# A change to a kernel

A Trainium2 kernel in raw Bass. Each change is traced through the code before it is run; then its result is given, and at the end why.

## The inputs

From the reference program:

~~~python
kernel_name = 'mk_prb_d2_jaxref_r4_2d12f4'
~~~

The reference program's inputs, by name, type and shape:

~~~text
L0_attn_x: float32 [1, 2048, 512]
L0_attn_Wqkv: float32 [512, 1536]
L0_attn_bqkv: float32 [1536]
L0_attn_Wo: float32 [512, 512]
L0_attn_bo: float32 [512]
L0_ffn_Wg: float32 [2, 512]
L0_ffn_W0a: float32 [1024, 512]
L0_ffn_b0a: float32 [1024]
L0_ffn_W0b: float32 [512, 1024]
L0_ffn_b0b: float32 [512]
L0_ffn_W1a: float32 [1024, 512]
L0_ffn_b1a: float32 [1024]
L0_ffn_W1b: float32 [512, 1024]
L0_ffn_b1b: float32 [512]
L1_attn_log_decay: float32 [16]
L1_attn_Wq: float32 [512, 512]
L1_attn_Wk: float32 [512, 512]
L1_attn_Wv: float32 [512, 512]
L1_attn_Wo: float32 [512, 512]
L1_attn_Wg1: float32 [512, 32]
L1_attn_Wg2: float32 [32, 512]
L1_attn_norm_w: float32 [512]
L1_ffn_w1: float32 [1408, 512]
L1_ffn_w2: float32 [1408, 512]
L1_ffn_w3: float32 [512, 1408]
~~~

## The kernel

This version passes the check below. Parts that the changes do not touch are left out, as marked.

~~~python
from contextlib import ExitStack
import numpy as np
import concourse.bass as bass
from concourse import mybir
F32 = mybir.dt.float32
F32R = mybir.dt.float32r
BF16 = mybir.dt.bfloat16
U32, I32 = mybir.dt.uint32, mybir.dt.int32
ALU = mybir.AluOpType
ACT = mybir.ActivationFunctionType
AX = mybir.AxisListType
P = 128
T = 2048
D = 512
KT = D // P
CH = 512
NCH = T // CH
NH = 16
HD = D // NH
HPG = P // HD
TT = CH // P
QT = T // P
NT = QT + 1
FH = 1024
# ... lines 25 to 27 left out
LN_EPS = 1e-5
NEG = -1e30
class Stage:
    def __init__(self, nc, name):
        self.nc, self.name, self.stack, self.sems = nc, name, ExitStack(), []
    def __enter__(self):
        return self
    def __exit__(self, *a):
        self.stack.__exit__(*a)
        self.nc.clear_and_free_semaphores(self.sems)
        self.nc.all_engine_barrier()
    def sb(self, name, shape, dt=F32):
        return self.stack.enter_context(self.nc.sbuf_tensor(f"{self.name}_{name}", shape, dt))
    def ps(self, name, shape):
        return self.stack.enter_context(self.nc.psum_tensor(f"{self.name}_{name}", shape, F32))
    def sem(self, name):
        self.sems.append(self.nc.alloc_semaphore(f"{self.name}_{name}"))
        return self.sems[-1]
    def block(self):
        return self.stack.enter_context(self.nc.Block())
class Chain:
    def __init__(self, eng, sem, base):
        self.eng, self.sem, self.base, self.n = eng, sem, base, 0
# ... lines 51 to 61 left out
def feat(ap):
    return ap.rearrange("(k p) t -> p k t", p=P)
def tok(ap, c):
    return ap[:, :, bass.ds(c * CH, CH)]
def some_rows(ap, c):
    return ap[bass.ds(c * CH, CH), :].rearrange("(t p) d -> p t d", p=P)
def rows_of(ap, c):
    return ap[c * CH:(c + 1) * CH, :].rearrange("(t p) d -> p t d", p=P)
class WeightSplit:
    def __init__(self, st, width, pieces, depth=4, stage=None):
        if stage is None:
            stage = [st.sb(f"wstage{i}", [P, width])[:] for i in range(depth)]
        self.pieces, self.stage, self.depth = pieces, stage, len(stage)
        self.loaded = [st.sem(f"w_loaded{i}") for i in range(self.depth)]
        self.hi_done = st.sem("w_hi_done")
        self.lo_done = st.sem("w_lo_done")
    def load(self, eng, j):
        src, hi, lo = self.pieces[j]
        if j >= self.depth:
            eng.wait_ge(self.lo_done, j - self.depth + 1)
        eng.dma_start(self.stage[j % self.depth][:, 0:src.shape[-1]], src).then_inc(self.loaded[j % self.depth], 16)
    def load_all(self, eng):
        for j in range(len(self.pieces)):
            self.load(eng, j)
    def hi(self, act, j):
        src, hi, lo = self.pieces[j]
        act.wait_ge(self.loaded[j % self.depth], 16 * (j // self.depth + 1))
        act.activation(hi, self.stage[j % self.depth][:, 0:src.shape[-1]], ACT.Copy).then_inc(self.hi_done, 1)
# ... lines 90 to 93 left out
        src, hi, lo = self.pieces[j]
# ... lines 95 to 97 left out
    def lo_all(self, eng):
        for j in range(len(self.pieces)):
            self.lo(eng, j)
    def wait(self, pe, n=None):
        pe.wait_ge(self.lo_done, len(self.pieces) if n is None else n)
# ... lines 103 to 105 left out
    def __init__(self, st, weights):
        self.weights = weights
        self.raw = [st.sb(f"q_raw{i}", [P, self.WIDTH]) for i in range(2)]
        self.below, self.above = st.sb("q_below", [P, self.WIDTH]), st.sb("q_above", [P, self.WIDTH])
        self.out = st.sb("q_out", [P, self.WIDTH], F32R)
        self.total, self.thr = st.sb("q_total", [P, P]), st.sb("q_thr", [P, 2])
        self.loaded = [st.sem(f"q_loaded{i}") for i in range(2)]
        self.summed, self.moved, self.thr_set = st.sem("q_summed"), st.sem("q_moved"), st.sem("q_thr_set")
        self.cut, self.made, self.stored = st.sem("q_cut"), st.sem("q_made"), st.sem("q_stored")
    def run(self, pool):
        pieces = [0, 0]
# ... lines 117 to 132 left out
        def load(src, k):
            pool.dma_start(self.raw[k % 2][:], pieces_of(src)[k]).then_inc(self.loaded[k % 2], 16)
            pieces[k % 2] += 1
        for j, (w_d, q_d, sums_d) in enumerate(self.weights):
# ... lines 137 to 182 left out
    pe.matmul(out, wh, xh, start=first, stop=False)
    pe.matmul(out, wh, xl, start=False, stop=False)
    return pe.matmul(out, wl, xh, start=False, stop=last)
# ... lines 186 to 195 left out
    def __init__(self, st, x, xh, xl, ident, turned_out, eps, raw=None):
        self.raw = x if raw is None else raw
        self.x, self.xh, self.xl, self.ident, self.out, self.eps = x, xh, xl, ident, turned_out, eps
# ... lines 199 to 203 left out
        self.normed, self.turned = st.sem("ln_normed"), st.sem("ln_turned")
        self.xh_ready, self.xl_ready = st.sem("ln_xh_ready"), st.sem("ln_xl_ready")
    def stats(self, dve, c, arrived):
        for t in range(TT):
            arrived(t)
            if t == 0 and c:
                dve.wait_ge(self.counted, c * TT)
            dve.bn_stats(self.halves[:, t, :], self.raw[c % 2][:, t, :]).then_inc(self.halved, 1)
        for t in range(TT):
            dve.wait_ge(self.halved, c * TT + t + 1)
            dve.bn_aggr(self.mv[c % 2][:, t, :], self.halves[:, t, :]).then_inc(self.counted, 1)
    def take_root(self, act, c):
        act.wait_ge(self.counted, (c + 1) * TT)
        if c:
            act.wait_ge(self.newton, c * self.LINKS)
        act.activation(self.root[:], self.mv[c % 2][:, :, 1], ACT.Sqrt, bias=self.eps[:, 0:1]).then_inc(self.root_ready, 1)
# ... lines 220 to 229 left out
    def turn(self, pe, c):
        if c:
            pe.wait_ge(self.xl_ready, c * KT)
        for t in range(TT):
            pe.wait_ge(self.normed, c * TT + t + 1)
            for k in range(KT):
                ins = pe.transpose(self.out[:, k, t * P:(t + 1) * P], self.x[c % 2][:, t, k * P:(k + 1) * P], self.ident)
                if t == TT - 1:
                    ins.then_inc(self.turned, 1)
    def high(self, act, c, k):
        act.wait_ge(self.turned, c * KT + k + 1)
        act.activation(self.xh[c % 2][:, k, :], self.out[:, k, :], ACT.Copy).then_inc(self.xh_ready, 1)
    def low(self, dve, c, k):
        dve.wait_ge(self.xh_ready, c * KT + k + 1)
        dve.tensor_tensor(self.xl[c % 2][:, k, :], self.out[:, k, :], self.xh[c % 2][:, k, :].bitcast(F32),
                          ALU.subtract).then_inc(self.xl_ready, 1)
def normed_qkv_stage(nc, w_d, bqk_d, bv_d, x_d, cst_d, wg_d, diff, xn_d, qh_d, ql_d, kh_d, kl_d, v_d, alibi):
    NQK, NP = 2 * KT, 2 * KT + TT
    STATS_AT, ROOT_AT, NORM_AT, GATES_AT, TURN_AT, HIGH_AT, LOW_AT = 0, 1, 2, 4, 5, 6, 7
    with Stage(nc, "qkv") as st:
        wh, wl = st.sb("wh", [P, KT, 3 * D], F32R), st.sb("wl", [P, KT, 3 * D], F32R)
        thirds = [(slice(j * D, (j + 1) * D), k) for j in range(3) for k in range(KT)]
        ws = WeightSplit(st, D, [(w_d[k * P:(k + 1) * P, s], wh[:, k, s], wl[:, k, s]) for s, k in thirds], len(thirds))
        bqk, bv = st.sb("bqk", [P, NQK]), st.sb("bv", [P, D])
        ident, eps = st.sb("ident", [P, P]), st.sb("eps", [P, 1])
        x = [st.sb(f"x{i}", [P, TT, D]) for i in range(2)]
        xh = [st.sb(f"xh{i}", [P, KT, CH], F32R) for i in range(2)]
        xl = [st.sb(f"xl{i}", [P, KT, CH], F32R) for i in range(2)]
# ... lines 258 to 260 left out
        hi, lo = st.sb("hi", [P, 4, CH], F32R), st.sb("lo", [P, 4, CH], F32R)
# ... lines 262 to 265 left out
        turned = st.ps("turned", [P, KT, CH])
        b_in, ident_in, eps_set = st.sem("b_in"), st.sem("ident_in"), st.sem("eps_set")
        first_in = [st.sem(f"first_in{t}") for t in range(TT)]
        x_in = [st.sem(f"x_in{i}") for i in range(2)]
        made, taken = st.sem("made"), st.sem("taken")
# ... lines 271 to 274 left out
        norm = TokenNorm(st, x, xh, xl, ident[:], turned, eps)
        block = st.block()
        @block.sync
        def _(sp):
            def load_x(c):
                if c >= 2:
                    sp.wait_ge(norm.turned, (c - 1) * KT)
                    sp.wait_ge(gated, (c - 1) * TT)
                    sp.wait_ge(xn_stored[c % 2], 16)
                sp.dma_start(x[c % 2][:], rows_of(x_d, c)).then_inc(x_in[c % 2], 16)
# ... lines 285 to 363 left out
            def first_tile(t):
                dve.wait_ge(first_in[t], 16)
            def chunk_in(c):
                return lambda t: dve.wait_ge(x_in[c % 2], ((c + 1) // 2) * 16) if t == 0 else None
            def low(n):
                dve.wait_ge(hi_ready, n + 1)
                dve.tensor_tensor(lo[:, n % 4, :], full[:, n % 4, :], hi[:, n % 4, :].bitcast(F32),
                                  ALU.subtract).then_inc(lo_ready, 1)
# ... lines 372 to 418 left out
        def _(pool):
            ws.lo_all(pool)
            for j, (src, dst) in enumerate(alibi):
                rows = rounded[0:src.shape[0], :]
# ... lines 423 to 428 left out
QROWS, SROWS, KROWS = 3 * HD, 3 * HD + 4, 3 * HD + 6
# ... lines 430 to 443 left out
class Route:
    def __init__(self, st):
        self.diff = st.sb("diff", [P, QT])
        self.idx, self.take = st.sb("idx", [P, NT], U32), st.sb("take", [P, NT], U32)
        self.f0, self.f1, self.expert = st.sb("f0", [P, NT]), st.sb("f1", [P, NT]), st.sb("expert", [P, NT], I32)
class Router:
    PAD, PARTS = 16, 5
    def __init__(self, st, rt, room, cst_d, ids_d, dump_d, idx_d, out):
        self.rt, self.cst_d, self.ids_d, self.dump_d, self.idx_d, self.out = rt, cst_d, ids_d, dump_d, idx_d, out
# ... lines 453 to 467 left out
    def load(self, eng):
        eng.dma_start(self.cst, self.cst_d).then_inc(self.cst_in, 16)
        eng.dma_start(self.ids[:], self.ids_d).then_inc(self.ids_in, 16)
    def count(self, dve):
# ... lines 472 to 520 left out
def attention_stage(nc, cst_d, aq_d, ak_d, qh_d, ql_d, kh_d, kl_d, v_d, att_d, sum_d, rt, route_d, w, ahead, ternary):
    with Stage(nc, "att") as st:
        cst = st.sb("cst", [P, 3, P])
        ident = st.sb("ident", [P, P], BF16)
# ... lines 525 to 531 left out
        turned = st.sb("turned", [P, P])
        split = turned[:, 0:2 * 2 * TT].rearrange("p (a h t) -> p a h t", a=2, h=2)
        rows = [st.sb(f"rows{i}", [2 * 2 * TT, P], F32R) for i in range(2)]
# ... lines 535 to 539 left out
        first_in = [st.sem(f"first_in{c}") for c in range(NCH)]
# ... lines 541 to 546 left out
        block = st.block()
# ... lines 548 to 551 left out
        ws = WeightSplit(st, FH, ahead, 2)
# ... lines 553 to 563 left out
        def _(sp):
            def load_queries(p, t, arrived):
                q, rows = qs[p % 2], slice(p * 2 * HD, (p + 1) * 2 * HD)
# ... lines 567 to 571 left out
            def load_keys(p, t, arrived):
                k, rows = ks[p % 2], slice(p * 2 * HD, (p + 1) * 2 * HD)
# ... lines 574 to 578 left out
            early, late, whole = slice(0, T - CH), slice(T - CH, T), slice(0, T)
# ... lines 580 to 612 left out
        def _(pe):
# ... lines 614 to 629 left out
            def turn(n, v):
                pe.wait_ge(max_step, (n + 1) * MAX_LINKS)
                if v:
                    pe.wait_ge(unit_taken, 2 * min(v, NG) - 1)
                pe.transpose(unit[:, 0, 0:P], turned[:], cst[:, 0, :]).then_inc(rows_made, 1)
# ... lines 635 to 697 left out
        def _(act):
# ... lines 699 to 704 left out
            def max_rows(n):
                p, c = divmod(n, NCH)
                act.wait_ge(rows_ready, n + 1)
                for part in range(2):
                    for h in range(2):
                        r = (part * 2 + h) * TT
                        dst = qs[p % 2][SROWS + part:SROWS + part + 1, h, c * CH:(c + 1) * CH]
# ... lines 712 to 779 left out
        def _(pool):
            pool.wait_ge(exped, 1)
            router.store(pool)
            for j in range(len(ahead)):
                ws.load(pool, j)
                if j:
                    ws.lo(pool, j - 1)
            ws.lo(pool, len(ahead) - 1)
            quantizer.run(pool)
def attention_constants():
# ... lines 790 to 792 left out
    hi = (slope.view(np.uint32) & np.uint32(0xFFFFF000)).view(np.float32)
# ... lines 794 to 799 left out
class ExpertWeights:
    def __init__(self, st, up_d, down_d, wo_d):
# ... lines 802 to 804 left out
        def pieces(e):
# ... lines 806 to 813 left out
def projection_stage(nc, w, rt, xg, ident, spread_d, cst_d, xn_d, x_d, att_d, sum_d, out_d):
# ... lines 815 to 817 left out
    with Stage(nc, "proj") as st:
# ... lines 819 to 824 left out
        ws = WeightSplit(st, FH, w.second, 3)
        at_in, x_in = ([st.sem(f"{n}{i}") for i in range(2)] for n in ("at_in", "x_in"))
        cleared, sum_in, spread_in, ident_in = st.sem("cleared"), st.sem("sum_in"), st.sem("spread_in"), st.sem("ident_in")
        inverted, widened, scaled = st.sem("inverted"), st.sem("widened"), st.sem("scaled")
        hi_ready, lo_ready = st.sem("hi_ready"), st.sem("lo_ready")
        made, added, stored = st.sem("made"), st.sem("added"), [st.sem(f"stored{i}") for i in range(2)]
        clamped, gathered = st.sem("clamped"), st.sem("gathered")
        block = st.block()
# ... lines 833 to 838 left out
        def _(sp):
# ... lines 840 to 854 left out
            sp.dma_start(ident[:], cst_d[:, 0, :]).then_inc(ident_in, 16)
            for n in range(NHC):
# ... lines 857 to 859 left out
                sp.dma_start(half_rows(out_d, n), y_half(n)).then_inc(stored[n % 2], 16)
# ... lines 861 to 864 left out
            sp.wait_ge(ident_in, 16)
        @block.tensor
        def _(pe):
# ... lines 868 to 879 left out
            for n in range(NHC):
                pe.wait_ge(lo_ready, n + 1)
                for t in range(PER):
# ... lines 883 to 889 left out
                    last.then_inc(made, 1)
# ... lines 891 to 893 left out
        def _(act):
# ... lines 895 to 897 left out
            for n in range(NHC):
                act.wait_ge(scaled, n + 1)
                if n >= 2:
                    act.wait_ge(made, (n - 1) * PER)
                act.activation(ath[n % 2][:], at[n % 2][:], ACT.Copy).then_inc(hi_ready, 1)
# ... lines 903 to 907 left out
        def _(dve):
# ... lines 909 to 912 left out
            def low(n):
                dve.wait_ge(hi_ready, n + 1)
                dve.tensor_tensor(atl[n % 2][:], at[n % 2][:], ath[n % 2][:].bitcast(F32), ALU.subtract).then_inc(lo_ready, 1)
# ... lines 916 to 921 left out
            for n in range(NHC):
# ... lines 923 to 925 left out
                dve.wait_ge(x_in[n % 2], (n // 2 + 1) * 16)
                for t in range(PER):
                    i = n * PER + t
                    dve.wait_ge(made, i + 1)
                    dve.tensor_tensor(y[:, i % 4, :], y[:, i % 4, :], acc[:, i % 4, :], ALU.add).then_inc(added, 1)
        @block.gpsimd
        def _(pool):
            pool.wait_ge(clamped, 1)
            for j in range(2):
                gather(pool, xg[j][:], xn_d, rt, j).then_inc(gathered, 16)
            ws.lo_all(pool)
            pool.wait_ge(gathered, 2 * 16)
# ... lines 938 to 940 left out
def experts_stage(nc, w, rt, xg, ident, ba_d, bb_d, bo_d, xn_d, x1a_d, x1_d):
    HT = FT // 2
    with Stage(nc, "moe") as st:
# ... lines 944 to 954 left out
        x_turned, xh_ready, xl_ready = st.sem("x_turned"), st.sem("xh_ready"), st.sem("xl_ready")
# ... lines 956 to 959 left out
        block = st.block()
        @block.sync
        def _(sp):
            for dst, src in ((ba, ba_d), (bb, bb_d), (bo, bo_d)):
                sp.dma_start(dst[:], src).then_inc(b_in, 16)
        @block.tensor
        def _(pe):
            def expert_cols(weights, e, a):
                return weights[:, bass.ds(e, 1), a:a + CH].rearrange("p a n -> p (a n)")
            def products(out, xh, xl, weights_h, weights_l, e, a, first, last):
                wh, wl = expert_cols(weights_h, e, a), expert_cols(weights_l, e, a)
# ... lines 971 to 973 left out
            def x_turn(j):
                if j >= 2:
                    pe.wait_ge(gathered[j % 2], j // 2 * 16)
                if j:
                    pe.wait_ge(xl_ready, j)
# ... lines 979 to 981 left out
            def up_half(j, half, e):
                if half == 0:
                    pe.wait_ge(xl_ready, j + 1)
# ... lines 985 to 1027 left out
        def _(act):
            def x_high(j):
# ... lines 1030 to 1032 left out
                act.activation(xth[j % 2][:], xt[:], ACT.Copy).then_inc(xh_ready, 1)
# ... lines 1034 to 1038 left out
            def h_high(j, half):
# ... lines 1040 to 1042 left out
                act.activation(hth[:, half], ht[:, half], ACT.Copy).then_inc(hh_ready, 1)
# ... lines 1044 to 1056 left out
        def _(dve):
            def x_low(j):
                dve.wait_ge(xh_ready, j + 1)
                dve.tensor_tensor(xtl[j % 2][:], xt[:], xth[j % 2][:].bitcast(F32), ALU.subtract).then_inc(xl_ready, 1)
# ... lines 1061 to 1077 left out
            def h_low(j, half):
                dve.wait_ge(hh_ready, 2 * j + half + 1)
                dve.tensor_tensor(htl[:, half], ht[:, half], hth[:, half].bitcast(F32), ALU.subtract).then_inc(hl_ready, 1)
# ... lines 1081 to 1117 left out
        def _(pool):
# ... lines 1119 to 1134 left out
            def put(j):
                pool.wait_ge(added, j + 1)
                pool.indirect_dma_start(x1_d, bass.IndirectOffsetOnAxis(ap=rt.idx[:, j:j + 1], axis=0),
                                        y[j % 3][:], None).then_inc(stored[j % 3], 16)
            pool.wait_ge(b_in, 3 * 16)
            for t in (ba, bb):
                pool.tensor_tensor(t[:, 0, :], t[:, 0, :], t[:, 1, :], ALU.subtract).then_inc(b_ready, 1)
# ... lines 1142 to 1156 left out
                        relu(j + 1, half)
                    base(j + 1)
# ... lines 1159 to 1230 stand in the diff
        w1, w2 = st.sb("w1", [P, KT, GH], F32R), st.sb("w2", [P, KT, GH], F32R)
        w3 = st.sb("w3", [P, GT, D], F32R)
        xh = [st.sb(f"xh{i}", [P, KT, CH], F32R) for i in range(2)]
        xl = [st.sb(f"xl{i}", [P, KT, CH], F32R) for i in range(2)]
# ... lines 1235 to 1237 left out
        u1, u2, down = st.ps("u1", [P, 2, CH]), st.ps("u2", [P, 2, CH]), st.ps("down", [P, TT, D])
        edges = [0, 2] + list(range(2 + LOAD, GT, LOAD)) + [GT]
        loads = [range(a, b) for a, b in zip(edges[:-1], edges[1:])]
        load_of = {f: i for i, fs in enumerate(loads) for f in fs}
        up_in, down_in = [st.sem(f"up_in{i}") for i in range(len(loads))], [st.sem(f"down_in{i}") for i in range(len(loads))]
        x_in, r_in = [st.sem(f"x_in{i}") for i in range(2)], st.sem("r_in")
# ... lines 1244 to 1247 left out
        block = st.block()
        LEAD = 2 * GT
        def load_weights(eng, i):
            fs = slice(loads[i][0] * P, (loads[i][-1] + 1) * P)
            for w, w_d in ((w1, w1_d), (w2, w2_d)):
                eng.dma_start(w[:, :, fs].bitcast(F32), w_d[:, fs].rearrange("(k p) n -> p k n", p=P)).then_inc(up_in[i], 16)
# ... lines 1254 to 1256 left out
        def _(sp):
            load_weights(sp, 0)
            for r, par, c in chunk_loop(sp):
                sp.wait_ge(downed, c * GT + GT)
                sp.dma_start(xh[par][:].bitcast(F32), tok(feat(xh_d), c)).then_inc(x_in[par], 16)
                sp.dma_start(xl[par][:].bitcast(F32), tok(feat(xl_d), c)).then_inc(x_in[par], 16)
                sp.wait_ge(y_ready, c + 1)
                sp.dma_start(resid[:], some_rows(resid_d, c)).then_inc(r_in, 16)
        @block.tensor
        def _(pe):
            pe.sem_inc(downed, LEAD)
            for r, par, c in chunk_loop(pe):
# ... lines 1269 to 1287 left out
                pe.wait_ge(x_in[par], r * 32 + 32)
# ... lines 1289 to 1296 left out
        def _(act):
            act.wait_ge(x_in[0], 32)
            for i in range(1, len(loads)):
                load_weights(act, i)
            for r, par, c in chunk_loop(act):
                def high(f):
                    n = par * GT + f
                    act.wait_ge(hid_ready, c * GT + f + 3)
                    act.wait_ge(downed, c * GT + f - 1 + LEAD)
                    act.activation(hh[:, n % 2, :], hid[:, n % 2, :], ACT.Copy).then_inc(hi_ready, 1)
# ... lines 1307 to 1313 left out
        def _(dve):
# ... lines 1315 to 1318 left out
            for r, par, c in chunk_loop(dve):
                def low(f):
                    n = par * GT + f
                    dve.wait_ge(hi_ready, c * GT + f + 1)
                    dve.tensor_tensor(hl[:, n % 2, :], hid[:, n % 2, :], hh[:, n % 2, :].bitcast(F32),
                                      ALU.subtract).then_inc(lo_ready, 1)
                for f in range(GT):
# ... lines 1326 to 1329 left out
                    low(f)
                dve.wait_ge(y_free, c + 1)
                dve.wait_ge(r_in, c * 16 + 16)
# ... lines 1333 to 1337 left out
        def _(pool):
            pool.sem_inc(y_free, 1)
            for r, par, c in chunk_loop(pool):
                wait_alone(pool, added, c + 2, passed)
                pool.dma_start(some_rows(out_d, c), y[:]).then_inc(stored, 16)
                pool.wait_ge(stored, c * 16 + 16)
                pool.sem_inc(y_free, 1)
# ... lines 1345 to 1356 stand in the diff
        self.at = {product: i for i, product in enumerate(order)}
    def made(self, kind, c, n=0):
        return self.at[kind, c, n] + 1
    def taken(self, kind, c, n=0):
        e = self.READER[kind]
        return e, sum(self.READER[p[0]] == e for p in self.order[:self.at[kind, c, n] + 1])
# ... lines 1363 to 1375 stand in the diff
        pair_decay = st.sb("pair_decay", [P, NH, P])
        q_decay = st.sb("q_decay", [P, KT, P])
        k_decay16, k_decay = st.sb("k_decay16", [P, NH]), st.sb("k_decay", [P, D])
        c_decay = st.sb("c_decay", [P, KT])
        xh, xl = st.sb("xh", [P, KT, CH], F32R), st.sb("xl", [P, KT, CH], F32R)
        qt, qd = st.sb("qt", [P, KT, CH]), st.sb("qd", [P, KT, CH])
        kt_, kd = st.sb("kt", [P, KT, CH]), st.sb("kd", [P, KT, TT, P])
        v = st.sb("v", [P, TT, D])
        gk, sig = st.sb("gk", [P, CH]), st.sb("sig", [P, KT, CH])
        dec = st.sb("dec", [P, KT, HPG, P])
        state = [st.sb(f"state{i}", [P, KT, P]) for i in range(2)]
        fresh, decayed = st.sb("fresh", [P, KT, P]), st.sb("decayed", [P, KT, P])
        o_copy = st.sb("o_copy", [P, 2, KT, P])
# ... lines 1389 to 1395 stand in the diff
        s_in, zeroed, expd, masked = st.sem("s_in"), st.sem("zeroed"), st.sem("expd"), st.sem("masked")
        g2_in = st.sem("g2_in")
# ... lines 1398 to 1404 stand in the diff
        gated, squared, ms_made = st.sem("gated"), st.sem("squared"), st.sem("ms_made")
        root_ready, newton = st.sem("root_ready"), st.sem("newton")
        normed, hi_ready, lo_ready = st.sem("normed"), st.sem("hi_ready"), st.sem("lo_ready")
        stored = st.sem("stored")
        block = st.block()
        LINKS = 5
        rg = Ring()
        def bank(kind, c, n=0):
            return ring[:, rg.at[kind, c, n] % BANKS, :]
        def wait_taken(eng, kind, c, n=0):
            e, count = rg.taken(kind, c, n)
            eng.wait_ge(taken[e], count)
        def arrived(eng, kind, c, n=0):
            eng.wait_ge(made, rg.made(kind, c, n))
# ... lines 1419 to 1440 stand in the diff
                freed = rg.freed(kind, c, n)
                if freed:
                    wait_taken(pe, *freed)
                return bank(kind, c, n)
            def projected(kind, c, n, w, x_first=False):
                out, s = slot(kind, c, n), slice(n * P, (n + 1) * P)
                for k in range(KT):
                    edge = (k == 0, k == KT - 1)
                    if x_first:
                        last = three_passes(pe, out, xh[:, k, s], xl[:, k, s], wh[w][:, k, :], wl[w][:, k, :], *edge)
# ... lines 1451 to 1456 stand in the diff
                for g in range(KT):
                    last = pe.matmul(mean_sq[g * HD:(g + 1) * HD, :], msel, sq[:, g, :], start=True, stop=True,
                                     skip_group_check=True)
                last.then_inc(ms_made, 1)
            def spread_inverses(c):
                pe.wait_ge(newton, (c + 1) * LINKS)
                pe.wait_ge(score_taken, (c + 1) * NI)
                for g in range(KT):
                    rows = slice(g * HD, (g + 1) * HD)
# ... lines 1466 to 1471 stand in the diff
                    for k in range(KT):
                        last = three_passes(pe, out, ogh[:, k, s], ogl[:, k, s], wh["o"][:, k, :], wl["o"][:, k, :],
                                            k == 0, k == KT - 1)
                    last.then_inc(made, 1)
            def gates(c):
                wait_taken(pe, "gk", c)
                if c:
                    pe.wait_ge(score_taken, c * NI)
                    pe.wait_ge(normed, c * KT)
                for g in range(KT):
                    rows = slice(g * HD, (g + 1) * HD)
                    last = pe.matmul(wide[:, g, :], g2[rows, :], gk[rows, :], start=True, stop=True)
                last.then_inc(gate_made, 1)
            def scores(c, t):
                s = slice(t * P, (t + 1) * P)
# ... lines 1487 to 1492 left out
                for g in range(KT):
                    for h in range(HPG):
                        rows = slice(h * HD, (h + 1) * HD)
# ... lines 1496 to 1498 left out
            def updates(c, t):
                n = c * TT + t
                if t == 0:
                    wait_taken(pe, "v", c, TT - 1)
                    wait_taken(pe, "turn", c, KT - 1)
# ... lines 1504 to 1507 left out
                for g in range(KT):
                    last = pe.matmul(upd[:, g * P:(g + 1) * P], kd[:, g, t, :], v[:, t, g * P:(g + 1) * P],
                                     start=True, stop=True)
                last.then_inc(updated, 1)
            def attend(c, t, g):
                n = c * TT + t
                s, out = slice(t * P, (t + 1) * P), slice(g * P, (g + 1) * P)
# ... lines 1515 to 1525 left out
                                     start=False, stop=True, skip_group_check=True)
                last.then_inc(o_made, 1)
# ... lines 1528 to 1551 stand in the diff
                    wait_taken(pe, "k", c, g)
                    for t in range(TT):
                        last = pe.transpose(out[:, t * P:(t + 1) * P], kt_[:, g, t * P:(t + 1) * P], ident)
                    last.then_inc(made, 1)
# ... lines 1556 to 1562 left out
            output(NCH - 1)
        @block.scalar
        def _(act):
            def take(dst, fn, kind, c, n=0):
                act.activation(dst, arrived(act, kind, c, n), fn).then_inc(taken["act"], 1)
# ... lines 1568 to 1570 left out
            def take_root(c):
                act.wait_ge(ms_made, c + 1)
                act.activation(root[:], mean_sq[:], ACT.Sqrt, bias=eps[:, 0:1]).then_inc(root_ready, 1)
            def high(c):
                if c:
                    act.wait_ge(made, rg.made("out", c - 1, TT - 1))
# ... lines 1577 to 1590 stand in the diff
                    act.wait_ge(scored, c * TT)
# ... lines 1592 to 1609 stand in the diff
                act.activation(sig[:], wide[:], ACT.Sigmoid).then_inc(gate_taken, 1)
                for t in range(TT):
# ... lines 1612 to 1615 left out
                    act.activation(o_copy[:, n % 2].rearrange("p g c -> p (g c)"), o[:], ACT.Copy).then_inc(o_taken, 1)
            square(NCH - 1)
            take_root(NCH - 1)
            high(NCH - 1)
        @block.vector
        def _(dve):
            def invert(c):
# ... lines 1623 to 1626 left out
                rsqrt_newton(dve, chain, inv[:], tmp[:], root[:], mean_sq[:], LN_EPS)
                assert chain.n == LINKS
            def normalize(c):
                dve.wait_ge(spread_made, c + 1)
                for g in range(KT):
                    dve.scalar_tensor_tensor(out=og[:, g, :], in0=og[:, g, :], scalar=nw[:, g:g + 1],
                                             in1=wide[:, g, :], op0=ALU.mult, op1=ALU.mult).then_inc(normed, 1)
                for g in range(KT):
# ... lines 1635 to 1640 stand in the diff
                    dve.tensor_tensor(y[:, t, :], y[:, t, :], arrived(dve, "out", c, t), ALU.add
                                      ).then_inc(taken["dve"], 1)
# ... lines 1643 to 1649 left out
            def advance(c, t):
# ... lines 1651 to 1659 left out
                if n:
                    dve.wait_ge(o_made, n * KT)
# ... lines 1662 to 1667 stand in the diff
                dve.tensor_tensor(pair_decay[:, s, :], pair_decay[:, s, :],
                                  causal.rearrange("p (a c) -> p a c", a=1).to_broadcast([P, HPG, P]),
                                  ALU.mult).then_inc(masked, 1)
            dve.tensor_copy(k_decay[:].rearrange("p (h d) -> p h d", d=HD),
# ... lines 1672 to 1677 stand in the diff
                for g in range(KT):
                    wait_taken(dve, "q", c, g)
                    dve.tensor_tensor(qd[:, g, :].rearrange("p (t c) -> p t c", c=P),
                                      qt[:, g, :].rearrange("p (t c) -> p t c", c=P),
# ... lines 1682 to 1688 stand in the diff
                    dve.tensor_tensor(kd[:, g, :, :], arrived(dve, "turn", c, g).rearrange("p (t f) -> p t f", f=P),
                                      k_decay[:, g * P:(g + 1) * P].rearrange("p (a f) -> p a f", a=1).to_broadcast([P, TT, P]),
                                      ALU.mult).then_inc(taken["dve"], 1)
# ... lines 1692 to 1696 left out
            normalize(NCH - 1)
            add_output(NCH - 1)
# ... lines 1699 to 1704 stand in the diff
                    n, s = c * TT + t, slice(t * P, (t + 1) * P)
# ... lines 1706 to 1722 left out
def build(nc, i, out):
# ... lines 1724 to 1727 left out
    v_d, att_d, sum_d = dram("v", [T, D]), dram("att", [D, T]), dram("softmax_sums", [NH, T])
    idx_d = dram("token_of_place", [NT * P, 1], U32)
    ternary = [(i[n], dram(f"{n}_ternary", list(i[n].shape)), dram(f"{n}_sums", [P])) for n in ("w1", "w2", "w3")]
    x1a_d, x1_d, y1_d = dram("x1a", [T, D]), dram("x1", [T + NT * P, D]), dram("y1", [T, D])
    zh_d, zl_d = dram("zn_hi", [D, T]), dram("zn_lo", [D, T])
    aq_d, ak_d = dram("alibi_q_rounded", [NH * 4, T]), dram("alibi_k_rounded", [NH * 6, T])
    with Stage(nc, "route") as st:
        rt = Route(st)
        normed_qkv_stage(nc, i["Wqkv"], i["bqk"], i["bv"], i["x"], i["att_cst"], i["Wg"], rt.diff, xn_d,
                         qh_d, ql_d, kh_d, kl_d, v_d, ((i["alibi_q"], aq_d), (i["alibi_k"], ak_d)))
        with Stage(nc, "moew") as wst:
            w = ExpertWeights(wst, (i["W0a"], i["W1a"]), (i["W0b"], i["W1b"]), i["L0_Wo"])
            attention_stage(nc, i["att_cst"], aq_d, ak_d, qh_d, ql_d, kh_d, kl_d, v_d, att_d, sum_d,
                            rt, (i["route_cst"], i["route_ids"], i["route_dump"], idx_d), w, w.first, ternary)
            with Stage(nc, "rows") as xst:
                xg = [xst.sb(f"xg{n}", [P, D]) for n in range(2)]
# ... lines 1744 to 1753 stand in the diff
    token = np.arange(QT)[None, :] * P + p
# ... lines 1755 to 1757 left out
def kernel(**inputs):
# ... lines 1759 to 1765 left out
    att_cst, alibi_q, alibi_k = attention_constants()
# ... lines 1767 to 1770 left out
    arrays = {
# ... lines 1772 to 1778 left out
        "Wg1": _np.tile(a["L1_attn_Wg1"], (1, HPG)),
# ... lines 1780 to 1793 left out
~~~

## The check

Each version is built for the chip and then run in the instruction-level simulator with its race detector on. The run must end, and the outputs must be finite and agree with the reference within bounds. A version can fail by a data race, a semaphore race, a deadlock, NaN or inf, wrong values, a read of memory that it has not written, or a refusal by the build. The simulator fills memory that was never written with NaN and refuses most reads of bytes that still belong to an earlier tile. The race detector takes semaphore waits and drains, with what follows from them, as order. Queue order serves between TensorE's matmuls and transposes, except in the row-tile case below; on another engine it does not order a compute instruction's write after an earlier compute instruction's read, whatever the distance. It also counts as data races, when nothing orders them, two engines on one PSUM bank and 32-partition quadrant, reads included; two matmuls from different row tiles of one tiling mode into one bank and quadrant; and two Pool instructions in which different Q7 cores both read or both write the same 16 partitions, the cores being counted from each operand's start partition. A wait on an engine's compute instruction covers its earlier compute instructions. Most reads of SBUF or PSUM bytes last written under another tensor's name are refused, padding included.

## Change 1, to the kernel above

~~~diff
--- before.py
+++ after.py
@@ -1159,72 +1159,6 @@
             put(NT - 1)
             for i in range(3):
                 pool.wait_ge(stored[i], len(range(i, NT, 3)) * 16)
-class LightningWeights:
-    NAMES = ("q", "k", "v", "o")
-    def __init__(self, st, w_d, wg1_d):
-        self.h = {n: st.sb(f"w{n}h", [P, KT, D], F32R) for n in self.NAMES}
-        self.l = {n: st.sb(f"w{n}l", [P, KT, D], F32R) for n in self.NAMES}
-        self.g1h, self.g1l = st.sb("g1h", [P, KT, P], F32R), st.sb("g1l", [P, KT, P], F32R)
-        self.pieces = [(w_d[n][k * P:(k + 1) * P, :], self.h[n][:, k, :], self.l[n][:, k, :])
-                       for n in self.NAMES for k in range(KT)]
-        self.pieces += [(wg1_d[k * P:(k + 1) * P, :], self.g1h[:, k, :], self.g1l[:, k, :]) for k in range(KT)]
-def second_norm_stage(nc, cst_d, x_d, zh_d, zl_d, pieces):
-    with Stage(nc, "norm2") as st:
-        ident, eps = st.sb("ident", [P, P]), st.sb("eps", [P, 1])
-        x = [st.sb(f"x{i}", [P, TT, D]) for i in range(2)]
-        xh = [st.sb(f"xh{i}", [P, KT, CH], F32R) for i in range(2)]
-        xl = [st.sb(f"xl{i}", [P, KT, CH], F32R) for i in range(2)]
-        turned = st.ps("turned", [P, KT, CH])
-        x_in, z_stored = ([st.sem(f"{n}{i}") for i in range(2)] for n in ("x_in", "z_stored"))
-        ident_in, eps_set = st.sem("ident_in"), st.sem("eps_set")
-        ws = WeightSplit(st, D, pieces, len(pieces))
-        norm = TokenNorm(st, x, xh, xl, ident[:], turned, eps)
-        block = st.block()
-        @block.sync
-        def _(sp):
-            def load_x(c):
-                if c >= 2:
-                    sp.wait_ge(norm.turned, (c - 1) * KT)
-                sp.dma_start(x[c % 2][:], rows_of(x_d, c)).then_inc(x_in[c % 2], 16)
-            load_x(0)
-            load_x(1)
-            sp.dma_start(ident[:], cst_d[:, 0, :]).then_inc(ident_in, 16)
-            for c in range(NCH):
-                if c + 2 < NCH:
-                    load_x(c + 2)
-                sp.wait_ge(norm.xl_ready, (c + 1) * KT)
-                for dst, src in ((zh_d, xh), (zl_d, xl)):
-                    sp.dma_start(tok(feat(dst), c), src[c % 2][:].bitcast(F32)).then_inc(z_stored[c % 2], 16)
-            for i in range(2):
-                sp.wait_ge(z_stored[i], NCH // 2 * 32)
-        @block.tensor
-        def _(pe):
-            pe.wait_ge(ident_in, 16)
-            for c in range(NCH):
-                norm.turn(pe, c)
-        @block.scalar
-        def _(act):
-            ws.load_all(act)
-            act.wait_ge(eps_set, 1)
-            for c in range(NCH):
-                norm.take_root(act, c)
-                if c >= 2:
-                    act.wait_ge(z_stored[c % 2], 32)
-                for k in range(KT):
-                    norm.high(act, c, k)
-                for j in range(c * len(pieces) // NCH, (c + 1) * len(pieces) // NCH):
-                    ws.hi(act, j)
-        @block.vector
-        def _(dve):
-            dve.memset(eps[:], LN_EPS).then_inc(eps_set, 1)
-            for c in range(NCH):
-                norm.stats(dve, c, lambda t: dve.wait_ge(x_in[c % 2], (c // 2 + 1) * 16))
-                norm.normalize(dve, c)
-                for k in range(KT):
-                    norm.low(dve, c, k)
-        @block.gpsimd
-        def _(pool):
-            ws.lo_all(pool)
 def glu_stage(nc, w1_d, w2_d, w3_d, xh_d, xl_d, resid_d, out_d):
     LOAD = 3
     with Stage(nc, "glu") as st:
@@ -1345,12 +1279,12 @@
 NI = TT * KT
 BANKS = 2
 class Ring:
-    READER = {"q": "act", "k": "act", "v": "act", "gk": "act", "turn": "dve", "out": "dve"}
+    READER = {"q": "act", "k": "act", "v": "act", "gk": "act", "norm": "dve", "turn": "dve", "out": "dve"}
     def __init__(self):
         order = []
-        for c in range(NCH + 1):
-            for kind, count, late in (("q", KT, 0), ("k", KT, 0), ("v", TT, 0), ("out", TT, 1),
-                                      ("gk", 1, 0), ("turn", KT, 0)):
+        for c in range(-1, NCH + 1):
+            for kind, count, late in (("q", KT, 0), ("k", KT, 0), ("v", TT, 0), ("gk", 1, 0),
+                                      ("norm", TT, -1), ("out", TT, 1), ("turn", KT, 0)):
                 if 0 <= c - late < NCH:
                     order += [(kind, c - late, n) for n in range(count)]
         self.order = order
@@ -1363,13 +1297,16 @@
     def freed(self, kind, c, n=0):
         i = self.at[kind, c, n] - BANKS
         return self.order[i] if i >= 0 else None
-def lightning_stage(nc, cst_d, w, wg2_d, decay_p_d, decay_f_d, norm_w_d, xh_d, xl_d, resid_d, out_d):
+def lightning_stage(nc, cst_d, w_d, wg1_d, wg2_d, decay_p_d, decay_f_d, norm_w_d, x_d, zh_d, zl_d, out_d):
     with Stage(nc, "lin") as st:
         NC = 4 * P + HD + KT * P + P + 1
         cst = st.sb("cst", [P, NC])
         at = np.cumsum([0, P, P, P, P, HD, KT * P, P, 1])
         dist, causal, cpos, diag, msel, spread, ident, kpos = (cst[:, a:b] for a, b in zip(at[:-1], at[1:]))
-        wh, wl, g1h, g1l = w.h, w.l, w.g1h, w.g1l
+        names = ("q", "k", "v", "o")
+        wh = {n: st.sb(f"w{n}h", [P, KT, D], F32R) for n in names}
+        wl = {n: st.sb(f"w{n}l", [P, KT, D], F32R) for n in names}
+        g1h, g1l = st.sb("g1h", [P, KT, P], F32R), st.sb("g1l", [P, KT, P], F32R)
         g2 = st.sb("g2", [P, P])
         ld_p, ld_f, nw = st.sb("ld_p", [P, KT]), st.sb("ld_f", [P, NH]), st.sb("nw", [P, KT])
         eps = st.sb("eps", [P, 1])
@@ -1389,7 +1326,14 @@
         og, sq = sig, qd
         ogh, ogl = st.sb("ogh", [P, KT, CH], F32R), st.sb("ogl", [P, KT, CH], F32R)
         root, inv, tmp = gk, st.sb("inv", [P, CH]), st.sb("tmp", [P, CH])
-        y = st.sb("y", [P, TT, D])
+        y, x = st.sb("y", [P, TT, D]), st.sb("x", [P, TT, D])
+        order = ("q", "k", "v", "g1", "o")
+        pieces = {n: [(w_d[n][k * P:(k + 1) * P, :], wh[n][:, k, :], wl[n][:, k, :]) for k in range(KT)] for n in names}
+        pieces["g1"] = [(wg1_d[k * P:(k + 1) * P, :], g1h[:, k, :], g1l[:, k, :]) for k in range(KT)]
+        ws = WeightSplit(st, D, [p for n in order for p in pieces[n]],
+                         stage=[y[:, t, :] for t in range(TT)] + [
+                             kd[:, g].rearrange("p t f -> p (t f)") for g in range(KT)])
+        norm = TokenNorm(st, [x, x], [xh, xh], [xl, xl], ident, None, eps)
         ring, upd, o = st.ps("ring", [P, BANKS, CH]), st.ps("upd", [P, CH]), st.ps("o", [P, CH])
         wide = st.ps("wide", [P, HPG, CH])
         mean_sq = upd
@@ -1398,7 +1342,8 @@
         scored, score_taken = st.sem("scored"), st.sem("score_taken")
         o_taken, decay_ready = st.sem("o_taken"), st.sem("decay_ready")
         gate_made, gate_taken, spread_made = st.sem("gate_made"), st.sem("gate_taken"), st.sem("spread_made")
-        x_in, r_in = st.sem("x_in"), st.sem("r_in")
+        x_in, r_in, z_stored = st.sem("x_in"), st.sem("r_in"), st.sem("z_stored")
+        first_in = [st.sem(f"first_in{t}") for t in range(TT)]
         made, taken = st.sem("made"), {e: st.sem(f"taken_{e}") for e in ("act", "dve")}
         qd_ready = st.sem("qd_ready")
         o_made, updated, fresh_ready, state_ready = (st.sem(n) for n in ("o_made", "updated", "fresh_ready", "state_ready"))
@@ -1419,22 +1364,33 @@
             return bank(kind, c, n)
         @block.sync
         def _(sp):
+            for t in range(TT):
+                sp.dma_start(x[:, t, :], rows_of(x_d, 0)[:, t, :]).then_inc(first_in[t], 16)
             for dst, src in ((cst, cst_d), (ld_p, decay_p_d), (ld_f, decay_f_d), (nw, norm_w_d)):
                 sp.dma_start(dst[:], src).then_inc(s_in, 16)
+            for j in range(2 * KT):
+                ws.load(sp, j)
             sp.dma_start(g2[:], wg2_d).then_inc(g2_in, 16)
             for c in range(NCH):
-                if c:
-                    sp.wait_ge(made, rg.made("gk", c - 1))
-                sp.dma_start(xh[:].bitcast(F32), tok(feat(xh_d), c)).then_inc(x_in, 16)
-                sp.dma_start(xl[:].bitcast(F32), tok(feat(xl_d), c)).then_inc(x_in, 16)
+                wait_taken(sp, "norm", c, TT - 1)
+                for dst, src in ((zh_d, xh), (zl_d, xl)):
+                    sp.dma_start(tok(feat(dst), c), src[:].bitcast(F32)).then_inc(z_stored, 16)
+                if c + 1 < NCH:
+                    sp.dma_start(x[:], rows_of(x_d, c + 1)).then_inc(x_in, 16)
+                if c == 0:
+                    for j in range(2 * KT, len(ws.pieces)):
+                        ws.load(sp, j)
                 if c:
                     wait_taken(sp, "out", c - 1, TT - 1)
                     sp.dma_start(rows_of(out_d, c - 1), y[:]).then_inc(stored, 16)
                     sp.wait_ge(stored, c * 16)
-                sp.dma_start(y[:], rows_of(resid_d, c)).then_inc(r_in, 16)
+                else:
+                    ws.wait(sp)
+                sp.dma_start(y[:], rows_of(x_d, c)).then_inc(r_in, 16)
             wait_taken(sp, "out", NCH - 1, TT - 1)
             sp.dma_start(rows_of(out_d, NCH - 1), y[:]).then_inc(stored, 16)
             sp.wait_ge(stored, NCH * 16)
+            sp.wait_ge(z_stored, NCH * 32)
         @block.tensor
         def _(pe):
             def slot(kind, c, n=0):
@@ -1451,6 +1407,13 @@
                     else:
                         last = three_passes(pe, out, wh[w][:, k, s], wl[w][:, k, s], xh[:, k, :], xl[:, k, :], *edge)
                 last.then_inc(made, 1)
+            def norm_turn(c):
+                for t in range(TT):
+                    out = slot("norm", c, t)
+                    pe.wait_ge(norm.normed, c * TT + t + 1)
+                    for k in range(KT):
+                        last = pe.transpose(out[:, k * P:(k + 1) * P], x[:, t, k * P:(k + 1) * P], ident)
+                    last.then_inc(made, 1)
             def mean_squares(c):
                 pe.wait_ge(squared, c + 1)
                 pe.wait_ge(fresh_ready, (c + 1) * TT)
@@ -1466,6 +1429,8 @@
                     last = pe.matmul(wide[:, g, :], spread[rows, g * P:(g + 1) * P], inv[rows, :], start=True, stop=True)
                 last.then_inc(spread_made, 1)
             def output(c):
+                if c == 0:
+                    ws.wait(pe)
                 pe.wait_ge(lo_ready, (c + 1) * KT)
                 for t in range(TT):
                     out, s = slot("out", c, t), slice(t * P, (t + 1) * P)
@@ -1528,24 +1493,35 @@
             pe.wait_ge(s_in, 4 * 16)
             pe.wait_ge(g2_in, 16)
             pe.wait_ge(zeroed, 2)
+            norm_turn(0)
             for c in range(NCH):
-                pe.wait_ge(x_in, c * 32 + 32)
+                wait_taken(pe, "norm", c, TT - 1)
+                if c == 0:
+                    ws.wait(pe, KT)
                 for m in range(KT):
                     projected("q", c, m, "q")
                 if c:
                     mean_squares(c - 1)
+                if c == 0:
+                    ws.wait(pe, 2 * KT)
                 for m in range(KT):
                     projected("k", c, m, "k")
                 if c:
                     spread_inverses(c - 1)
+                if c == 0:
+                    ws.wait(pe, 3 * KT)
                 for t in range(TT):
                     projected("v", c, t, "v", True)
-                if c:
-                    output(c - 1)
+                if c == 0:
+                    ws.wait(pe, 4 * KT)
                 out = slot("gk", c)
                 for k in range(KT):
                     last = three_passes(pe, out, g1h[:, k, :], g1l[:, k, :], xh[:, k, :], xl[:, k, :], k == 0, k == KT - 1)
                 last.then_inc(made, 1)
+                if c + 1 < NCH:
+                    norm_turn(c + 1)
+                if c:
+                    output(c - 1)
                 gates(c)
                 for g in range(KT):
                     out = slot("turn", c, g)
@@ -1577,14 +1553,30 @@
                 for g in range(KT):
                     act.wait_ge(normed, c * KT + g + 1)
                     act.activation(ogh[:, g, :], og[:, g, :], ACT.Copy).then_inc(hi_ready, 1)
+            def split(names):
+                for j, n in enumerate(order):
+                    if n in names:
+                        for k in range(KT):
+                            ws.hi(act, j * KT + k)
+            def norm_high(c):
+                if c:
+                    act.wait_ge(z_stored, c * 32)
+                for t in range(TT):
+                    rows = arrived(act, "norm", c, t).rearrange("p (k n) -> p k n", n=P)
+                    act.activation(xh[:, :, t * P:(t + 1) * P], rows, ACT.Copy).then_inc(norm.xh_ready, 1)
             act.wait_ge(s_in, 4 * 16)
             for h in range(NH):
+                if h == NH // 2:
+                    act.wait_ge(zeroed, 2)
+                    norm.take_root(act, 0)
                 act.activation(pair_decay[:, h, :], dist, ACT.Exp, scale=ld_f[:, h:h + 1]).then_inc(expd, 1)
             for g in range(KT):
                 act.activation(q_decay[:, g, :], cpos, ACT.Exp, scale=ld_p[:, g:g + 1]).then_inc(expd, 1)
             act.activation(k_decay16[:], ld_f[:], ACT.Exp, scale=kpos).then_inc(expd, 1)
             act.activation(c_decay[:], ld_p[:], ACT.Exp, scale=float(P)).then_inc(expd, 1)
-            act.wait_ge(zeroed, 2)
+            split(("q",))
+            norm_high(0)
+            split(("k",))
             for c in range(NCH):
                 if c:
                     square(c - 1)
@@ -1592,18 +1584,26 @@
                     act.wait_ge(qd_ready, c * KT)
                 for g in range(KT):
                     take(qt[:, g, :], ACT.Silu, "q", c, g)
+                if c + 1 < NCH:
+                    norm.take_root(act, c + 1)
                 if c:
                     take_root(c - 1)
+                else:
+                    split(("v", "g1"))
                 for g in range(KT):
                     take(kt_[:, g, :], ACT.Silu, "k", c, g)
                 if c:
                     high(c - 1)
                     act.wait_ge(o_made, c * NI)
+                else:
+                    split(("o",))
                 for t in range(TT):
                     take(v[:, t, :], ACT.Silu, "v", c, t)
                 if c:
                     act.wait_ge(newton, c * LINKS)
                 take(gk[:], ACT.Copy, "gk", c)
+                if c + 1 < NCH:
+                    norm_high(c + 1)
                 if c:
                     act.wait_ge(lo_ready, c * KT)
                 act.wait_ge(gate_made, c + 1)
@@ -1635,6 +1635,16 @@
                     dve.wait_ge(hi_ready, c * KT + g + 1)
                     dve.tensor_tensor(ogl[:, g, :], og[:, g, :], ogh[:, g, :].bitcast(F32),
                                       ALU.subtract).then_inc(lo_ready, 1)
+            def first_tile(t):
+                dve.wait_ge(first_in[t], 16)
+            def chunk_in(c):
+                return lambda t: dve.wait_ge(x_in, c * 16) if t == 0 else None
+            def norm_low(c):
+                for t in range(TT):
+                    s = slice(t * P, (t + 1) * P)
+                    dve.wait_ge(norm.xh_ready, c * TT + t + 1)
+                    dve.tensor_tensor(xl[:, :, s], arrived(dve, "norm", c, t).rearrange("p (k n) -> p k n", n=P),
+                                      xh[:, :, s].bitcast(F32), ALU.subtract).then_inc(taken["dve"], 1)
             def add_output(c):
                 dve.wait_ge(r_in, c * 16 + 16)
                 for t in range(TT):
@@ -1662,6 +1672,9 @@
                 dve.tensor_tensor(state[(n + 1) % 2][:], decayed[:], fresh[:], ALU.add).then_inc(state_ready, 1)
             dve.memset(state[0][:], 0.0).then_inc(zeroed, 1)
             dve.memset(eps[:], LN_EPS).then_inc(zeroed, 1)
+            norm.stats(dve, 0, first_tile)
+            norm.normalize(dve, 0)
+            norm_low(0)
             dve.wait_ge(expd, NH + KT + 2)
             for g in range(KT):
                 s = slice(g * HPG, (g + 1) * HPG)
@@ -1672,6 +1685,8 @@
                             k_decay16[:].rearrange("p (h a) -> p h a", a=1).to_broadcast([P, NH, HD])).then_inc(masked, 1)
             dve.wait_ge(masked, KT + 1)
             for c in range(NCH):
+                if c + 1 < NCH:
+                    norm.stats(dve, c + 1, chunk_in(c + 1))
                 if c:
                     invert(c - 1)
                     dve.wait_ge(ms_made, c)
@@ -1682,7 +1697,13 @@
                                       q_decay[:, g:g + 1, :].to_broadcast([P, TT, P]), ALU.mult).then_inc(qd_ready, 1)
                 if c:
                     normalize(c - 1)
+                if c + 1 < NCH:
+                    norm.normalize(dve, c + 1)
+                    norm_low(c + 1)
+                if c:
                     add_output(c - 1)
+                else:
+                    ws.wait(dve)
                 for g in range(KT):
                     if c and g == 0:
                         dve.wait_ge(updated, c * TT)
@@ -1699,6 +1720,7 @@
         @block.gpsimd
         def _(pool):
             pool.wait_ge(zeroed, 2)
+            ws.lo_all(pool)
             pool.wait_ge(expd, NH + KT + 2)
             for c in range(NCH):
                 for t in range(TT):
@@ -1744,10 +1766,8 @@
                 ident = xst.sb("ident", [P, P])
                 projection_stage(nc, w, rt, xg, ident, i["spread_heads"], i["att_cst"], xn_d, i["x"], att_d, sum_d, x1a_d)
                 experts_stage(nc, w, rt, xg, ident, i["ba"], i["bb"], i["bo"], xn_d, x1a_d, x1_d)
-    with Stage(nc, "linw") as st:
-        w = LightningWeights(st, {n: i[f"W{n}"] for n in "qkvo"}, i["Wg1"])
-        second_norm_stage(nc, i["att_cst"], x1_d, zh_d, zl_d, w.pieces)
-        lightning_stage(nc, i["lin_cst"], w, i["Wg2"], i["decay_p"], i["decay_f"], i["norm_w"], zh_d, zl_d, x1_d, y1_d)
+    lightning_stage(nc, i["lin_cst"], {n: i[f"W{n}"] for n in "qkvo"}, i["Wg1"], i["Wg2"], i["decay_p"], i["decay_f"],
+                    i["norm_w"], x1_d, zh_d, zl_d, y1_d)
     glu_stage(nc, *(q for _, q, _ in ternary), zh_d, zl_d, y1_d, out)
 def routing_constants():
     p, c = np.arange(P)[:, None], np.arange(P)[None, :]
~~~

### Trace

1. Hunks in order.
- Removes `LightningWeights` and `second_norm_stage`, with their semaphores and PSUM `turned`.
- `Ring` gains kind `norm` (reader dve); order starts at c=-1; `gk` and `norm` precede `out`.
- `lightning_stage` takes `w_d, wg1_d, x_d, zh_d, zl_d` and allocates the weights itself.
- Adds `x`, a `WeightSplit` staged in `y` and `kd`, and a `TokenNorm` with single buffers `[x, x]`, `[xh, xh]`, `[xl, xl]`.
- Adds semaphores `z_stored`, `first_in`.
- SP: loads of x and weights, z stores, y loads from `x_d`.
- PE: `norm_turn`, weight waits, `output(c-1)` moved behind gk and norm.
- ACT: `split`, `norm_high`, `norm.take_root`, an earlier `zeroed` wait.
- DVE: `stats`, `normalize`, `norm_low`, `ws.wait(dve)`.
- Pool: `ws.lo_all` before its loop. `build` drops the outer stage.

2. Does the ring order match the engines? The list is norm0 at 0-3, q0 4-7, k0 8-11, v0 12-15, gk0 16, norm1 17-20, turn0 21-24, then q1, k1, v1, gk1, norm2, out0, turn1. The last groups are gk3, out2, turn3, out3. PE emits `norm_turn(0)`, then per c: q, k, v, gk, `norm_turn(c + 1)`, `output(c - 1)`, turn. DVE takes norm0, norm1, turn0, norm2, out0, turn1, and finally out2, turn3, out3. ACT takes q, k, v, gk. The counts from `taken` therefore meet the right instructions.

3. A norm bank has two readers, ACT and DVE, but `freed` names DVE alone. DVE's `norm_low` opens with `dve.wait_ge(norm.xh_ready, c * TT + t + 1)`, so its `taken["dve"]` follows the ACT read, and ACT and DVE do not meet in one bank. PE's tile t+2 in that bank waits for the count; t+1 uses the other bank. norm1 t0 (17) waits for v3 (15), t1 for gk0 (16). No bank conflict arises.

4. Single `xh`, `xl`: can chunk c+1 overwrite them while in use? `norm_high(c+1)` waits `z_stored` at (c+1)*32, the full total of all stores issued, so no partial count can meet it. It also waits `made` for a norm tile issued after gk of chunk c, the last matmuls that read `xh` or `xl`. DVE's earlier read of `xh` precedes those matmuls through `wait_taken(pe, "norm", c, TT - 1)`. DVE's write of `xl` sits behind `xh_ready` and inherits all of this.

5. Single `x`: SP reloads after `wait_taken(sp, "norm", c, TT - 1)`. That count implies the last norm transpose of PE, and DVE's own earlier reads. `chunk_in(c + 1)` waits `x_in >= (c+1)*16`: chunk 1 is the first increment to 16, chunk 3 the third to 48, with one load in flight. Chunk 0 uses one semaphore per tile. `mv` alternates, and stats(c+1) is behind the x load, hence behind earlier DVE reads. The body of `TokenNorm.normalize` and its buffers are left out; they serve the same order in the qkv stage.

6. Weight staging: depth is TT+KT = 8, so SP's first 8 loads need no wait. Load 8 waits `lo_done` 1, load 19 waits 12. ACT splits 0-3, runs `norm_high(0)`, splits 4-7, then 8-15 after the q takes, and 16-19 after the k takes. PE waits 4, 8, 12, 16 for q, k, v, g1 and 20 in `output(0)`, matching `order`. The view `kd[:, g]` flattens [4,128] to 512 contiguous elements; g1 pieces use 128 columns.

7. Are the staging bytes clean before their real use? SP runs `ws.wait(sp)` before loading y(0), and DVE runs `ws.wait(dve)` before the turn writes to `kd`. Both mean 20 Pool reads complete, each behind its ACT read (the printed passing class supplies `hi_done`; the lines of `lo` are left out). `y` is filled whole by DMA and `kd` whole by turns, under their own names.

8. Startup deadlock? DVE memsets, then stats(0) after `first_in`; ACT's `take_root(0)` stands halfway through the Exps and needs only that. PE needs `s_in`, `g2_in`, `zeroed`, all issued without a wait on PE. DVE's `expd` wait follows `norm_low(0)`; ACT signals all of `expd` before `norm_high(0)`. No cycle.

9. Trip c=0: SP passes norm0, stores z, and issues x(1) before the loads that wait on `lo_done`. ACT takes q, then `take_root(1)` needs stats(1), which needs x(1) only. The v, g1 loads need lo 1-8, whose hi are done. DVE `norm_low(1)` needs ACT behind gk, which needs lo 16. SP, ACT and Pool supply that without DVE's later work. The trip completes.

10. Trip c=1: DVE stats(2) needs x(2), issued by SP after norm1 and before it waits for out0. ACT then does `take_root(0)`; DVE invert(0), qd, normalize(0), normalize(2). PE `norm_turn(2)` follows gk1, ACT takes gk after newton, `norm_high(2)` follows, then DVE `add_output(0)` with y(0) present. PE `output(0)` waits `lo_ready` 4, produced by normalize(0) ahead of `norm_low(2)`. In trip 3 the norm branches vanish and SP's final waits total 4*16 and 4*32. No wait lacks its source.

11. Aliases: `root` is `gk`; ACT still waits newton before taking gk. `og` is `sig`; the sigmoid still waits `lo_ready`. Moving `output` later moves only a reader of `ogh`, `ogl`; ACT's `high` still waits `made` of out, by the new index.

12. Operands: the transposes are fp32 into an fp32 bank, four disjoint column blocks; a later transpose overwrites its own columns only. DVE has one PSUM input and one SBUF input, which the Trainium skill's PSUM page allows. Pool touches SBUF only. `rearrange("p (k n) -> p k n")` puts feature block k beside tokens of tile t, agreeing with `xh[:, :, t*P...]`. Values hold.

13. Space, in bytes per partition. cst 4740; weights 65536; g1 4096; g2 512; ld_p, ld_f, nw, eps 100: 74984. pair_decay 8192, q_decay 2048, k_decay16 64, k_decay 2048, c_decay 16: 87352. xh/xl, qt/qd, kt/kd 49152: 136504. v 8192, gk 2048, sig 8192, dec 8192: 163128. state 4096, fresh/decayed 4096, o_copy 4096: 175416. ogh/ogl 16384, inv/tmp 4096, y and x 16384: 212280. The Trainium skill's SBUF page gives about 208 KiB usable, leaving a few hundred bytes. TokenNorm's statistics are left out; per chunk they are a few floats per token tile (halves 96 if six per tile, two mv of 32, root 16), so some 200 to 300. Padding of small tensors adds about a hundred. It appears to fit, narrowly. PSUM: ring 2, upd 1, o 1, wide 4, so 8 banks, unchanged.

14. Weighing: no race, cycle or bad index was found. The remaining doubt is the SBUF margin of a few hundred bytes, which would be a build refusal. The riskiest new access is the overwrite of the single `xh`, closed by `act.wait_ge(z_stored, c * 32)` with the `made` wait in `arrived`. The forecast is a pass.

Verdict before the run: it passes the check (chance of passing: 77 in 100).

### Result

The version passed the check. It also gave the right result on a Trainium2 chip.

## Why change 1 passed

A near version deadlocked:

~~~text
DeadlockException: Deadlock detected!
simulate(): machine quiescent with 52 timeline(s) still parked — deadlock:
  core 0 I-14138: parked on SemWait { wait: SyncWait { sync_type: semaphore, id: 109, ant_name: Some("lin_w_lo_done"), wait_mode: sem_ge_imm, wait_value: Some(9), wait_reg: None }, receive_overhead_ns: 0 }
  core 0 I-14284: parked on SemWait { wait: SyncWait { sync_type: semaphore, id: 138, ant_name: Some("lin_taken_act"), wait_mode: sem_ge_imm, wait_value: Some(5), wait_reg: None }, receive_overhead_ns: 29 }
~~~

From that version to this one:

~~~diff
--- before.py
+++ after.py
@@ -1376,9 +1376,9 @@
                 for dst, src in ((zh_d, xh), (zl_d, xl)):
                     sp.dma_start(tok(feat(dst), c), src[:].bitcast(F32)).then_inc(z_stored, 16)
+                if c + 1 < NCH:
+                    sp.dma_start(x[:], rows_of(x_d, c + 1)).then_inc(x_in, 16)
                 if c == 0:
                     for j in range(2 * KT, len(ws.pieces)):
                         ws.load(sp, j)
-                if c + 1 < NCH:
-                    sp.dma_start(x[:], rows_of(x_d, c + 1)).then_inc(x_in, 16)
                 if c:
                     wait_taken(sp, "out", c - 1, TT - 1)
~~~

The easiest place to break is SP's first trip, where one queue feeds both `x` and the staged weights. `ws.load` for piece j of 8 or more waits `lo_done` at j-7, so piece 16 waits for 9, which is the low half of piece 8, the first v piece. ACT makes piece 8's high half in `split(("v", "g1"))`, which stands behind `norm.take_root(act, c + 1)`. That root needs stats(1) from DVE, and stats(1) waits `x_in` at 16.

This version issues `sp.dma_start(x[:], rows_of(x_d, c + 1)).then_inc(x_in, 16)` before those loads, so the chain runs forward. The near version put it after them. SP then stood at piece 16, with x(1) queued behind it, and the circle closed through DVE, ACT and Pool.

The message fits. I-14138 waits `lin_w_lo_done` at 9, which matches piece 16. I-14284 waits `lin_taken_act` at 5, likely PE's slot for the third k tile, which needs the first k tile read after four q tiles. ACT cannot read it because it is stuck at the root. The message prints ids and not engines. That waits held in program order on one queue block later instructions follows from the code and the message.

The trace in hindsight. Step 9 decided it: it says SP "issues x(1) before the loads that wait on `lo_done`", which is the order the near version reversed. Its "needs x(1) only" is too narrow: stats(1) also has `dve.wait_ge(self.counted, c * TT)`, a count of 4, met by stats(0). Step 11's "moves only a reader of ogh, ogl" is false: `output` also reads `wh["o"]` and `wl["o"]`, writes ring banks and increments `made`; step 2 covers that new order.

The recounted ring indices, waits of 1 to 12 on `lo_done` and 212280 bytes agree with the code. Steps 5, 7 and 13 lean on left-out lines of `TokenNorm` and `WeightSplit`. The pass settles the space doubt: the build accepted the allocation.

To carry over. When one queue issues both staged loads that wait for a free buffer and the input of the next trip, follow each load that waits to the engine that frees its buffer, and check that neither this engine nor any engine it waits for needs the input queued behind that load in order to free it.
